# A change to a kernel

A Trainium2 kernel in raw Bass. Each change is traced through the code before it is run; then its result is given, and at the end why.

## The inputs

From the reference program:

~~~python
kernel_name = 'mk_decoder_postln_d1_seqx_r8_0e14db'
~~~

The reference program's inputs, by name, type and shape:

~~~text
x: float32 [32, 56, 128]
ctx_1024: float32 [32, 1500, 128]
L0_attn_w_attn: float32 [128, 384]
L0_attn_b_attn: float32 [384]
L0_attn_w_proj: float32 [128, 128]
L0_attn_b_proj: float32 [128]
L0_xattn_wq: float32 [128, 128]
L0_xattn_wk: float32 [128, 128]
L0_xattn_wv: float32 [128, 128]
L0_xattn_wo: float32 [128, 128]
L0_xattn_rel_bias: float32 [32, 16]
L0_ffn_w1_w: float32 [512, 128]
L0_ffn_w1_s: float32 [512]
L0_ffn_w2_w: float32 [512, 128]
L0_ffn_w2_s: float32 [512]
L0_ffn_h1_w: float32 [512, 512]
L0_ffn_h1_s: float32 [512]
L0_ffn_h2_w: float32 [512, 512]
L0_ffn_h2_s: float32 [512]
L0_ffn_w3_w: float32 [128, 512]
L0_ffn_w3_s: float32 [128]
~~~

## The kernel

This version passes the check below. Parts that the changes do not touch are left out, as marked.

~~~python
from contextlib import ExitStack
import numpy as np
import concourse.bass as bass
from concourse import mybir
F32 = mybir.dt.float32
BF16 = mybir.dt.bfloat16
ALU = mybir.AluOpType
ACT = mybir.ActivationFunctionType
AX = mybir.AxisListType
B, T, C, S = 32, 56, 128, 1500
H, DH = 16, 8
HID = 512
P = 128
EPS = 1e-5
TOK = B * T
GB = 8
NG = B // GB
GT = GB * T
TT = 2 * T
NTG = GT // TT
PAIRS = H // 2
SLOTS = 6
KRUNS = (3, 2, 1)
QPART = (0, 0, 0, 1, 1, 2)
ROWS = 2 * SLOTS * DH
C_ROW = ROWS
M_ROW = ROWS + 3
AUG = ROWS + 6
HT = H * T
HALF = HT // 2
ST = -(-S // P)
CH = 500
NCH = S // CH
RING = 3
BODY = 6
TRIPS = 4
NEAR = 146
URANGE = NEAR + T - 1
VG = 6
A_COLS, B_COLS = 3 * T, 2 * T
PIECES = 5
MASKED = -10000000000.0
LOWEST = -3.0e38
def st_rows(j):
    return min(P, S - j * P)
class Shared:
    pass
def stack_k(sp, d, m, u, signal):
    r = u % RING
    for a in range(2):
        row = a * SLOTS * DH
        for parts in KRUNS:
            sp.dma_start(m.kst[row:row + parts * DH, r, :, :],
                         d["kparts"][r, a, 0:parts, :, :].rearrange("i (e p) s -> (i e) p s", e=DH)).then_inc(signal, 16)
            row += parts * DH
def stack_q(sp, d, m, n, u, signal):
    for a in range(2):
        sp.dma_start(m.qst[a * SLOTS * DH:(a + 1) * SLOTS * DH, u % RING, :, a * T:(a + 1) * T],
                     d["qslots"][a, :, :, bass.ds(n * T, T)].rearrange(
                         "i (e p) t -> (i e) p t", e=DH)).then_inc(signal, 16)
def self_attention_block(nc, d, m):
    with ExitStack() as ctx:
        sem = lambda n: ctx.enter_context(nc.semaphore("sa_" + n))
        sb = lambda n, sh, dt=F32: ctx.enter_context(nc.sbuf_tensor(n, sh, dt))
        xt = m.xh[:, 0, :]
        qt, kt, at, qrest = (m.xh[:, i, :].rearrange("p (g n) -> p g n", g=NG) for i in (1, 2, 3, 4))
        res = m.x1[:, :, :].rearrange("p (g i) c -> p g i c", g=NG)
        wqkv, wproj, wq = sb("wqkv", [C, 3 * C]), sb("wproj", [C, C]), sb("wq", [C, C])
        bqk, bv, bproj, mask = sb("bqk", [C, 2]), sb("bv", [T, C]), sb("bproj", [TT, C]), sb("mask", [T, T])
        v = sb("v", [T, NG, GB, C])
        sc = sb("sc", [T, NG, GB, T])
        x1t = qt
        pt = at[0:T, :, :]
        smx, ssum, srec = sb("smx", [T, NG, GB]), sb("ssum", [T, NG, GB]), sb("srec", [T, NG, GB])
        stats, mv = sb("stats", [TT, NG, NTG, 6]), sb("mv", [TT, NG, NTG, 2])
        sd, rstd = sb("sd", [TT, NG, NTG]), sb("rstd", [TT, NG, NTG])
        qpart = sb("qpart", [C, 3, TOK], BF16)
# ... lines 78 to 84 left out
        wk, kpart = sb("wk0", [C, C]), sb("kpart0", [C, 3, S], BF16)
        ps = ctx.enter_context(nc.psum_tensor("sa_ps", [P, 8, 512], F32))
# ... lines 87 to 95 left out
        s_wk, s_kp, s_kf, s_kr, s_kw, s_kl = (sem(n) for n in ("wk", "kp", "kf", "kr", "kw", "kl"))
        block = ctx.enter_context(nc.Block())
        K_AT, K_BANK = {0: 0, 3: 1, 5: 2}, (6, 6, 2)
        NEAR_AT = {6: 0, 7: 1}
        def schedule(stages):
            number = {"pt": 2, "x1": 4, 6: 5}
            for tau in range(NG + 5):
                yield tau, "start"
                for st in stages:
                    if 0 <= tau - number.get(st, st) < NG:
                        yield tau - number.get(st, st), st
        NLD = 16 * 9
        @block.sync
        def _(sp):
            sp.dma_start(rel[:, :], d["rel_bias"]).then_inc(s_ur, 16)
            sp.dma_start(onehot[:, :], d["onehot"]).then_inc(s_ur, 16)
            sp.dma_start(wk[:, :], d["wk"]).then_inc(s_wk, 16)
            sp.dma_start(ctxt[0], d["ctxT"][0:C, :]).then_inc(s_cx[0], 16)
            for dst, src in ((wqkv, d["w_attn"]), (bqk, d["b_qk"]), (wproj, d["w_proj"]),
                             (wq, d["wq"]), (mask, d["mask"])):
                sp.dma_start(dst[:, :], src).then_inc(s_ld, 16)
            sp.dma_start(xt, d["xT"]).then_inc(s_ld, 16)
            sp.dma_start(bv[:, :], d["b_v"].broadcast_to([T, C])).then_inc(s_ld, 16)
            sp.dma_start(bproj[:, :], d["b_proj"].broadcast_to([TT, C])).then_inc(s_ld, 16)
            sp.dma_start(m.ident[:, :], d["ident"]).then_inc(s_ld, 16)
            sp.dma_start(m.x1[:, :, :], d["x"].rearrange("(i p) c -> p i c", p=TT)).then_inc(s_xn, 16)
            sp.dma_start(far[:, :], d["rel_bias"][31:32, :]).then_inc(s_far, 16)
            sp.wait_ge(s_ue, 1)
            sp.dma_start(d["skew"], u_sb[:, :].unsqueeze(1).broadcast_to([H, T, URANGE])).then_inc(s_ud, 16)
            sp.dma_start(ctxt[1], d["ctxT"][C:2 * C, :]).then_inc(s_cx[1], 16)
            sp.wait_ge(s_mem, 2)
            sp.dma_start(m.kst[ROWS:AUG, :, :, :].rearrange("k r p (a s) -> k (r p a) s", a=2),
                         ones[:, :].unsqueeze(1).broadcast_to([AUG - ROWS, 2 * RING * PAIRS, S // 2])).then_inc(s_kz, 16)
            sp.wait_ge(s_fd, 4)
            for r in range(RING):
                sp.dma_start(m.qst[C_ROW:C_ROW + 3, r, :, :].rearrange("i p c -> i (p c)"),
                             c_parts[:, :, :]).then_inc(s_kz, 16)
            sp.wait_ge(s_ud, 16)
            skewed = d["skew"].rearrange("(p a) t u -> a p (t u)", a=2)
            for a in range(2):
                src = skewed[a][:, T - 1:T - 1 + T * (URANGE - 1)].rearrange("p (t u) -> t p u", t=T)
                sp.dma_start(m.near_nat[a * T:(a + 1) * T, :, :], src[:, :, 0:NEAR]).then_inc(s_un, 16)
            for n in range(RING):
                sp.wait_ge(s_kr, 3 * n + 3)
                if n == 0:
                    sp.dma_start(ctxt[0], d["ctxT"][2 * C:3 * C, :]).then_inc(s_cx[2], 16)
                for i in range(3):
                    sp.dma_start(d["kparts"][n, :, i, :, :], kpart[:, i, :]).then_inc(s_kw, 16)
                sp.wait_ge(s_kw, 48 * (n + 1))
                stack_k(sp, d, m, n, s_kl)
            for g in range(NG):
                sp.wait_ge(s_q3, g + 1)
                for slot, i in enumerate(QPART):
                    sp.dma_start(d["qslots"][:, slot, :, g * GT:(g + 1) * GT],
                                 qpart[:, i, g * GT:(g + 1) * GT]).then_inc(m.s_qd[g], 16)
                if g == 0:
                    sp.wait_ge(m.s_qd[0], 16 * SLOTS)
                    for n in range(RING):
                        stack_q(sp, d, m, n, n, s_ql)
            sp.wait_ge(s_ql, 32 * RING)
            sp.wait_ge(s_kz, 16 * (1 + RING))
            sp.wait_ge(s_kl, 96 * RING)
        @block.gpsimd
        def _(pool):
            nc.gpsimd.memset(m.qst[:, :, :, :], 0.0).then_inc(s_mem, 1)
            nc.gpsimd.memset(ones[:, :], 1.0).then_inc(s_mem, 1)
            nc.gpsimd.memset(eps[:, :], EPS).then_inc(s_xb, 1)
            for n in range(RING):
                pool.wait_ge(s_kf, 3 * n + 3)
                nc.gpsimd.tensor_tensor(kpart[:, 1, :], k_left, kpart[:, 0, :], ALU.subtract).then_inc(s_kr, 1)
                pool.wait_ge(s_kr, 3 * n + 1)
                nc.gpsimd.tensor_tensor(k_left, k_left, kpart[:, 0, :], ALU.subtract).then_inc(s_kr, 1)
                pool.wait_ge(s_kr, 3 * n + 2)
                nc.gpsimd.tensor_tensor(kpart[:, 2, :], k_left, kpart[:, 1, :], ALU.subtract).then_inc(s_kr, 1)
                if n == 0:
                    pool.wait_ge(s_ld, NLD)
                    pool.wait_ge(s_xn, 16)
                    nc.gpsimd.tensor_tensor(m.x1[:, :, :], m.x1[:, :, :],
                                            bproj[:, :].unsqueeze(1).broadcast_to([TT, NG * NTG, C]),
                                            ALU.add).then_inc(s_xb, 1)
                    pool.wait_ge(s_xb, 2)
            pool.wait_ge(s_kr, 3 * RING)
            nc.gpsimd.memset(m.vals[:, :, :, :], 1.0).then_inc(s_mem, 1)
# ... lines 179 to 272 left out
        def _(act):
            for g, st in schedule((5, 0, 3, 1, 4, 6)):
                if st == "start" and g in K_AT:
                    n = K_AT[g]
                    if n:
                        act.wait_ge(s_kw, 48 * n)
                        act.wait_ge(s_kr, 3 * n)
                    for c in range(NCH):
                        act.wait_ge(s_kp, 3 * n + c + 1)
                        cols, src = slice(c * CH, (c + 1) * CH), ps[:, K_BANK[n] + c % 2, 0:CH]
                        nc.scalar.copy(kpart[:, 0, cols], src)
                        nc.scalar.copy(k_left[:, cols], src).then_inc(s_kf, 1)
                if (g, st) == (0, "start"):
                    act.wait_ge(s_ld, NLD)
                if st == 0:
                    act.wait_ge(s_q, g + 1)
                    nc.scalar.activation(qt[:, g, :], ps[:, 0, 0:GT], ACT.Identity, bias=bqk[:, 0:1]).then_inc(s_qe, 1)
                if st == 1:
                    act.wait_ge(s_sub, g + 1)
                    nc.scalar.activation(sc[:, g, :, :], sc[:, g, :, :], ACT.Exp).then_inc(s_e, 1)
                if st == 3:
                    act.wait_ge(s_o, g + 1)
                    nc.scalar.copy(at[:, g, :], ps[:, 6, 0:GT]).then_inc(s_oe, 1)
                if st == 4:
                    act.wait_ge(s_var, g + 1)
                    act.wait_ge(s_xb, 1)
                    nc.scalar.activation(sd[:, g, :], mv[:, g, :, 1], ACT.Sqrt, bias=eps[:, 0:1]).then_inc(s_sd, 1)
                if st == 5:
                    act.wait_ge(s_x1t, g + 1)
                    nc.scalar.copy(x1t[:, g, :], ps[:, 1, 0:GT]).then_inc(s_x1e, 1)
                if st == 6:
                    act.wait_ge(s_qx, g + 1)
                    nc.scalar.copy(qpart[:, 0, g * GT:(g + 1) * GT], ps[:, 0, 0:GT]).then_inc(s_q1, 1)
        @block.vector
        def _(dve):
            count = [0]
            def link(ins):
                count[0] += 1
                ins.then_inc(s_ch, 1)
                dve.wait_ge(s_ch, count[0])
# ... lines 313 to 315 left out
            for g, st in schedule((2, 0, 1, "pt", 4, 6, "x1")):
# ... lines 317 to 354 left out
                if st == 2:
                    dve.wait_ge(s_e, g + 1)
                    link(nc.vector.tensor_reduce(ssum[:, g, :], scg, AX.X, ALU.add))
                    link(nc.vector.reciprocal(srec[:, g, :], ssum[:, g, :]))
                    nc.vector.tensor_tensor(scg, scg, bc(srec), ALU.mult).then_inc(s_p, 1)
                if st == "pt":
                    dve.wait_ge(s_pt, g + 1)
                    nc.vector.tensor_copy(pt[:, g, :], ps[0:T, 5, 0:GT]).then_inc(s_pte, 1)
                if st == 4:
                    dve.wait_ge(s_y, g + 1)
                    dve.wait_ge(s_xb, 2)
                    nc.vector.tensor_tensor(res[:, g, :, :].rearrange("p i c -> p (i c)"), ps[0:TT, 7, :],
                                            res[:, g, :, :].rearrange("p i c -> p (i c)"),
                                            ALU.add).then_inc(s_ye, 1)
                    dve.wait_ge(s_ye, g + 1)
                    for i in range(NTG):
# ... lines 371 to 382 left out
                if st == 6:
                    q = lambda i: qpart[:, i, g * GT:(g + 1) * GT]
                    dve.wait_ge(s_q1, g + 1)
                    nc.vector.tensor_tensor(qrest[:, g, :], ps[:, 0, 0:GT], q(0), ALU.subtract).then_inc(s_qr, 1)
                    dve.wait_ge(s_qr, g + 1)
                    link(nc.vector.tensor_copy(q(1), qrest[:, g, :]))
                    nc.vector.tensor_tensor(q(2), qrest[:, g, :], q(1), ALU.subtract).then_inc(s_q3, 1)
def cross_attention_block(nc, d, m):
    with ExitStack() as ctx:
        sem = lambda n: ctx.enter_context(nc.semaphore("ca_" + n))
        sb = lambda n, sh, dt=F32: ctx.enter_context(nc.sbuf_tensor(n, sh, dt))
        wk, wv = sb("wk", [C, C]), sb("wv", [C, C])
        sel = sb("sel", [P, 2, P])
        ctxt = sb("ctxt", [C, RING, S])
        k_left, kpart = sb("k_left", [C, S]), sb("kpart", [C, 3, S], BF16)
        e_sb = sb("e_sb", [P, RING, HT])
        near_out = sb("near_out", [TT, 2, NEAR])
        cmax, nmax = sb("cmax", [TT, 2, 1 + NCH, PAIRS]), sb("nmax", [TT, PAIRS])
        nmp, nm_left = sb("nmp", [PAIRS, 3, TT], BF16), sb("nm_left", [PAIRS, TT])
        x_sb, den, rec = sb("x_sb", [P, PIECES * T]), sb("den", [P, PIECES * T]), sb("rec", [P, PIECES * T])
        max_ps = ctx.enter_context(nc.psum_tensor("max_ps", [P, 2, 512], F32))
        st_ps = ctx.enter_context(nc.psum_tensor("st_ps", [P, 2, 2, 512], F32))
        pv_ps = ctx.enter_context(nc.psum_tensor("pv_ps", [P, 512], F32))
        misc = ctx.enter_context(nc.psum_tensor("misc", [P, 512], F32))
        s_w = sem("w")
        s_ctx = [sem(f"ctx{r}") for r in range(RING)]
        s_kw, s_q = [sem(f"kw{i}") for i in range(3)], [sem(f"q{r}") for r in range(RING)]
        s_kl = [sem(f"kl{r}") for r in range(RING)]
        s_md = [sem(f"md{r}") for r in range(2)]
        s_mx, s_st, s_kp, s_vp, s_nt, s_pv, s_dn = (sem(n) for n in ("mx", "st", "kp", "vp", "nt", "pv", "dn"))
        s_k1, s_kf, s_k2, s_ve, s_ex, s_xr, s_nr, s_dr = (
            sem(n) for n in ("k1", "kf", "k2", "ve", "ex", "xr", "nr", "dr"))
        s_kr, s_k3, s_np = sem("kr"), sem("k3"), sem("np")
        s_mr, s_nb, s_nm, s_rc, s_xh = (sem(n) for n in ("mr", "nb", "nm", "rc", "xh"))
        block = ctx.enter_context(nc.Block())
        def batch(g, u):
            return BODY * g + u
        def run(iteration):
            def whole(eng):
                for b in range(FIRST, 2):
                    iteration(0, b)
                with eng.Fori(0, TRIPS) as g:
                    for k in range(BODY):
                        iteration(g, 2 + k)
                for b in range(2 + BODY * TRIPS, B + 1):
                    iteration(0, b)
            return whole
        def filled(g, n, ring, step):
            return BODY // ring * step * g + step * (n // ring + 1)
        def later(g, n):
            return not isinstance(g, int) or RING <= n < B
        def wait(eng, s, v):
            if not isinstance(v, int) or v > 0:
                eng.wait_ge(s, v)
        def live(g, n):
            return not isinstance(g, int) or 0 <= n < B
        FIRST = -2
        M0 = 6
        CHUNKS = PAIRS * NCH
        MISC = {0: ("k", 0, 3), 1: ("k", 1, 3), 2: ("k", 2, 3), 3: ("den", 0, -1),
                4: ("v", 0, 1), 5: ("v", 1, 1), 6: ("nmt", 0, 1), 7: ("v", 2, 1)}
        NM, K1, K2, REC_A, REC_B, XH = M0 - 1, 3, 6, 4, 5, 7
        def max_items(g, u, j):
            for i in range(2):
                lag, n = (1, 2 * (j + ST - M0) + i) if j < M0 else (2, 2 * (j - M0) + i)
                if live(g, u + lag):
                    yield lag, n, n // PAIRS, n % PAIRS
        def misc_user(g, u, j):
            user = MISC.get(j)
            return user if user and (later if user[0] == "k" else live)(g, u + user[2]) else None
        def misc_free(pe, g, u, j):
            for back in range(1, 4 * ST):
                uu, jj = u + (j - back) // ST, (j - back) % ST
                user = misc_user(g, uu, jj)
                if user:
# ... lines 458 to 463 left out
                    else:
                        pe.wait_ge(s_dr if kind == "den" else s_nr, n + 1)
                    return
        @block.tensor
        def _(pe):
            def scores(g, u, j):
                if j == 0:
                    pe.wait_ge(s_md[u % 2], filled(g, u, 2, 48))
                wait(pe, s_ex, batch(g, u) * ST + j - 1)
                K = st_rows(j)
                for p in range(PAIRS):
                    mm = nc.tensor.matmul(st_ps[0:K, j % 2, p // 4, (p % 4) * TT:(p % 4 + 1) * TT],
                                          m.kst[0:AUG, u % RING, p, j * P:j * P + K],
                                          m.qst[0:AUG, u % RING, p, :],
                                          start=True, stop=True)
                mm.then_inc(s_st, 1)
# ... lines 480 to 490 left out
            def values(g, u, j):
# ... lines 492 to 496 left out
                K = st_rows(j)
# ... lines 498 to 510 left out
            def iteration(g, u):
                for j in range(ST):
                    if live(g, u):
                        scores(g, u, j)
                    chunks = list(max_items(g, u, j))
                    if chunks:
                        max_chunk(g, u, chunks[0])
                    pv = (g, u - 1, ST - 2 + j) if j < 2 else (g, u, j - 2)
                    if live(g, pv[1]):
                        values(*pv)
                    if chunks:
                        max_chunk(g, u, chunks[1])
                    user = misc_user(g, u, j)
                    if not user:
                        continue
                    kind, part, lag = user
                    if isinstance(g, int) and u == -1:
                        pe.wait_ge(s_w, 16 * 4)
                    misc_free(pe, g, u, j)
                    n, r = batch(g, u + lag), (u + lag) % RING
                    if kind in ("k", "v") and part == 0:
                        pe.wait_ge(s_ctx[r], filled(g, u + lag, RING, 16))
                    if kind == "k":
                        nc.tensor.matmul(misc[:, 0:CH], wk[:, :], ctxt[:, r, part * CH:(part + 1) * CH],
                                         start=True, stop=True).then_inc(s_kp, 1)
                    if kind == "v":
                        for i in range(4):
                            t = 4 * part + i
                            mm = nc.tensor.matmul(misc[0:st_rows(t), i * C:(i + 1) * C],
                                                  ctxt[:, r, t * P:t * P + st_rows(t)], wv[:, :],
                                                  start=True, stop=True)
                        mm.then_inc(s_vp, 1)
                    if kind == "den":
                        pe.wait_ge(s_xr, n + 1)
                        nc.tensor.matmul(misc[:, 0:A_COLS], sel[:, 0, :], x_sb[:, 0:A_COLS], start=True, stop=True)
                        nc.tensor.matmul(misc[:, A_COLS:A_COLS + B_COLS], sel[:, 1, :],
                                         x_sb[:, A_COLS:A_COLS + B_COLS], start=True, stop=True).then_inc(s_dn, 1)
                    if kind == "nmt":
                        pe.wait_ge(s_nm, n + 1)
                        nc.tensor.transpose(misc[0:PAIRS, 0:TT], nmax[:, :], m.ident[0:TT, 0:TT]).then_inc(s_nt, 1)
            run(iteration)(pe)
        @block.vector
        def _(dve):
            def iteration(g, u):
                b = batch(g, u)
                for j in range(ST):
                    if j < 2 and live(g, u):
                        dve.wait_ge(s_st, b * ST + j + 1)
                        if j == 0:
                            t, near = st_ps[:, 0, :, 0:HALF], m.near_t0[:, :].rearrange("p (a c) -> p a c", a=2)
                        else:
                            t = st_ps[0:NEAR - P, 1, :, 0:HALF].rearrange("p a (h t) -> p a h t", t=T)
                            t = t[:, :, :, T - NEAR + P:T]
                            near = m.near_t1[:, :].rearrange("p (a h t) -> p a h t", a=2, t=T)
                            near = near[:, :, :, T - NEAR + P:T]
                        nc.vector.tensor_tensor(t, t, near, ALU.add).then_inc(s_nb, 1)
                    for lag, n, c, p in max_items(g, u, j):
                        dve.wait_ge(s_mx, (b + lag) * CHUNKS + n + 1)
                        r = (u + lag) % 2
                        ins = nc.vector.tensor_reduce(cmax[:, r, c, p:p + 1],
                                                      max_ps[0:TT, n % 2, (NEAR if c == 0 else 0):CH],
                                                      AX.X, ALU.max)
                        if c == 0:
                            ins = nc.vector.tensor_tensor_reduce(
                                out=near_out[:, n % 2, :], in0=max_ps[0:TT, n % 2, 0:NEAR], in1=m.near_nat[:, p, :],
                                scale=1.0, scalar=LOWEST, op0=ALU.add, op1=ALU.max, accum_out=cmax[:, r, NCH, p:p + 1])
                        ins.then_inc(s_mr, 1)
                    if j == NM and live(g, u + 1):
                        dve.wait_ge(s_mr, (b + 2) * CHUNKS)
                        wait(dve, s_nt, b + 1)
                        nc.vector.tensor_reduce(nmax[:, :], cmax[:, (u + 1) % 2, :, :].rearrange("q c p -> q p c"),
                                                AX.X, ALU.max, negate=True).then_inc(s_nm, 1)
                    if live(g, u - 1):
                        if j == REC_A:
                            dve.wait_ge(s_dr, b)
                            nc.vector.reciprocal(rec[:, 0:A_COLS], den[:, 0:A_COLS]).then_inc(s_rc, 1)
                        if j == REC_B:
                            nc.vector.reciprocal(rec[:, A_COLS:A_COLS + B_COLS],
                                                 den[:, A_COLS:A_COLS + B_COLS]).then_inc(s_rc, 1)
                        if j == XH:
                            dve.wait_ge(s_rc, 2 * b)
                            nc.vector.tensor_tensor(m.xh[:, :, bass.ds((b - 1) * T, T)],
                                                    x_sb[:, :].rearrange("p (i t) -> p i t", i=PIECES),
                                                    rec[:, :].rearrange("p (i t) -> p i t", i=PIECES),
                                                    ALU.mult).then_inc(s_xh, 1)
            run(iteration)(dve)
        @block.scalar
        def _(act):
            def v_copy(n, u, c):
                act.wait_ge(s_vp, 3 * n + c + 1)
                src = misc[:, :].rearrange("p (i n) -> p i n", i=4)
                dst = m.vals[:, u % 2, 4 * c:4 * c + 4, :]
                parts = ((P, 0, 4),) if c < 2 else ((P, 0, 3), (st_rows(ST - 1), 3, 4))
                for K, a, z in parts:
                    nc.scalar.copy(dst[0:K, a:z, 0:128].rearrange("p i (g n) -> p i g n", g=4)[:, :, :, 0:24],
                                   src[0:K, a:z, 0:96].rearrange("p i (g n) -> p i g n", g=4))
                    ins = nc.scalar.copy(
                        dst[0:K, a:z, 128:192].rearrange("p i (g n) -> p i g n", g=2)[:, :, :, 0:16],
                        src[0:K, a:z, 96:128].rearrange("p i (g n) -> p i g n", g=2))
                ins.then_inc(s_ve, 1)
            def iteration(g, u):
                b = batch(g, u)
                for j in range(ST):
                    if live(g, u):
                        w = b * ST + j
                        if j < 2:
                            act.wait_ge(s_nb, 2 * b + j + 1)
                        act.wait_ge(s_st, w + 1)
                        wait(act, s_pv, w - RING + 1)
                        K = st_rows(j)
                        nc.scalar.activation(e_sb[0:K, j % RING, :].rearrange("p (a c) -> p a c", a=2),
                                             st_ps[0:K, j % 2, :, 0:HALF], ACT.Exp).then_inc(s_ex, 1)
                    if j == 1 and live(g, u - 1):
                        act.wait_ge(s_pv, b * ST)
                        wait(act, s_xh, b - 1)
                        nc.scalar.copy(x_sb[:, :], pv_ps[:, 0:PIECES * T]).then_inc(s_xr, 1)
                    user = misc_user(g, u, j)
                    if user:
                        kind, part, lag = user
                        n = batch(g, u + lag)
                        if kind == "k":
                            act.wait_ge(s_kp, 3 * (n - RING) + part + 1)
                            if part == 0:
                                wait(act, s_k3, n - RING)
                            cols = slice(part * CH, (part + 1) * CH)
                            nc.scalar.copy(k_left[:, cols], misc[:, 0:CH]).then_inc(s_kf, 1)
                        if kind == "v":
                            v_copy(n, u + lag, part)
                        if kind == "den":
                            act.wait_ge(s_dn, n + 1)
                            nc.scalar.copy(den[:, :], misc[:, 0:PIECES * T]).then_inc(s_dr, 1)
                        if kind == "nmt":
                            act.wait_ge(s_nt, n + 1)
                            if live(g, u):
                                act.wait_ge(s_md[u % 2], filled(g, u, 2, 48))
                            nc.scalar.copy(nmp[:, 0, :], misc[0:PAIRS, 0:TT])
                            nc.scalar.copy(nm_left[:, :], misc[0:PAIRS, 0:TT]).then_inc(s_nr, 1)
                    if j == K1 and later(g, u + 3):
                        act.wait_ge(s_kf, 3 * (b + 1))
                        wait(act, s_kw[0], 16 * b)
                        nc.scalar.copy(kpart[:, 0, :], k_left[:, :]).then_inc(s_k1, 1)
                    if j == K2 and later(g, u + 3):
                        act.wait_ge(s_kr, b + 1)
                        wait(act, s_kw[1], 16 * b)
                        nc.scalar.copy(kpart[:, 1, :], k_left[:, :]).then_inc(s_k2, 1)
            run(iteration)(act)
        @block.gpsimd
        def _(pool):
            def iteration(g, u):
                b = batch(g, u)
                if later(g, u + 3):
                    pool.wait_ge(s_k1, b + 1)
                    nc.gpsimd.tensor_tensor(k_left[:, :], k_left[:, :], kpart[:, 0, :],
                                            ALU.subtract).then_inc(s_kr, 1)
                if live(g, u + 1):
                    done = 3 * (b + 1)
                    pool.wait_ge(s_nr, b + 2)
                    if later(g, u + 3):
                        pool.wait_ge(s_kr, b + 1)
                    nc.gpsimd.tensor_tensor(nmp[:, 1, :], nm_left[:, :], nmp[:, 0, :],
                                            ALU.subtract).then_inc(s_np, 1)
                    pool.wait_ge(s_np, done + 1)
                    nc.gpsimd.tensor_tensor(nm_left[:, :], nm_left[:, :], nmp[:, 0, :],
                                            ALU.subtract).then_inc(s_np, 1)
                    pool.wait_ge(s_np, done + 2)
                    nc.gpsimd.tensor_tensor(nmp[:, 2, :], nm_left[:, :], nmp[:, 1, :],
                                            ALU.subtract).then_inc(s_np, 1)
                    pool.wait_ge(s_np, done + 3)
                if later(g, u + 3):
                    pool.wait_ge(s_k2, b + 1)
                    wait(pool, s_kw[2], 16 * b)
                    nc.gpsimd.tensor_tensor(kpart[:, 2, :], k_left[:, :], kpart[:, 1, :],
                                            ALU.subtract).then_inc(s_k3, 1)
                    pool.wait_ge(s_k3, b + 1)
            run(iteration)(pool)
        @block.sync
        def _(sp):
            def load_ctx(n, u):
                sp.dma_start(ctxt[:, u % RING, :], d["ctxT"][bass.ds(n * C, C), :]).then_inc(s_ctx[u % RING], 16)
            def store_k(u, i):
                sp.dma_start(d["kparts"][u % RING, :, i, :, :], kpart[:, i, :]).then_inc(s_kw[i], 16)
            def iteration(g, u):
                b = batch(g, u)
                if later(g, u + 2):
                    sp.wait_ge(s_st, b * ST)
                    stack_q(sp, d, m, b + 2, u + 2, s_q[(u + 2) % RING])
                    for i in range(3):
                        sp.wait_ge(s_kw[i], 16 * b)
                    stack_k(sp, d, m, u + 2, s_kl[(u + 2) % RING])
                if later(g, u + 3):
                    sp.wait_ge(s_k1, b + 1)
                    store_k(u + 3, 0)
                if live(g, u + 1):
                    sp.wait_ge(s_np, 3 * (b + 2))
                    for i in range(3):
                        sp.dma_start(m.qst[M_ROW + i:M_ROW + i + 1, (u + 1) % RING, :, :],
                                     nmp[:, i, :]).then_inc(s_md[(u + 1) % 2], 16)
                if live(g, u + 4):
                    if live(g, u + 1):
                        sp.wait_ge(s_vp, 3 * (b + 2))
                    load_ctx(b + 4, u + 4)
                if later(g, u + 3):
                    sp.wait_ge(s_k2, b + 1)
                    store_k(u + 3, 1)
                if later(g, u + 3):
                    sp.wait_ge(s_k3, b + 1)
                    store_k(u + 3, 2)
            for dst, src in ((wk, d["wk"]), (wv, d["wv"])):
                sp.dma_start(dst[:, :], src).then_inc(s_w, 16)
            for i in range(2):
                sp.dma_start(sel[:, i, :], d["sel"][i]).then_inc(s_w, 16)
            for n in range(2):
                load_ctx(n, n)
            for g in range(NG):
                sp.wait_ge(m.s_qd[g], 16 * SLOTS)
            sp.dma_start(m.wo[:, :, :], d["wo"]).then_inc(m.s_wo, 16)
            run(iteration)(sp)
            sp.wait_ge(s_xh, B)
def ffn_block(nc, d, m):
    KC = HID // P
    with ExitStack() as ctx:
        sem = lambda n: ctx.enter_context(nc.semaphore("ff_" + n))
        sb = lambda n, sh, dt=F32: ctx.enter_context(nc.sbuf_tensor(n, sh, dt))
        w1, w2, w3 = sb("w1", [C, HID]), sb("w2", [C, HID]), sb("w3", [P, KC, C])
        h1, h2 = sb("h1", [P, KC, HID]), sb("h2", [P, KC, HID])
        scales, s3 = sb("scales", [P, 4, KC]), sb("s3", [TT, C])
        res, x2 = sb("f_res", [TT, NG, NTG, C]), sb("x2", [TT, NG, NTG, C])
# ... lines 738 to 742 left out
        ps = ctx.enter_context(nc.psum_tensor("ff_ps", [P, 8, 512], F32))
        s_ld, s_y, s_ye, s_var, s_sd, s_x2, s_t, s_te = (sem(n) for n in ("ld", "y", "ye", "var", "sd", "x2", "t", "te"))
        s_mm, s_g, s_u, s_h1, s_h2, s_y3, s_y3e = (sem(n) for n in ("mm", "g", "u", "h1", "h2", "y3", "y3e"))
        s_out, s_o, s_ch, s_eps = (sem(n) for n in ("out", "o", "ch", "eps"))
        block = ctx.enter_context(nc.Block())
        NLD = 16 * 10
        BANKS = 6
# ... lines 750 to 753 left out
        def bank(n):
            return 2 + n % BANKS
        Y_BANK = (0, 7, 6, 5)
        def free(pe, n):
            if n < BANKS and bank(n) in Y_BANK:
                pe.wait_ge(s_ye, Y_BANK.index(bank(n)) + 1)
            if n >= BANKS:
                kind, g, o, w = items[n - BANKS]
                s = {("in", 0): s_g, ("in", 1): s_u, ("h1", 0): s_h1, ("h2", 0): s_h2}[kind, w]
                pe.wait_ge(s, g * KC + o + 1)
        @block.sync
        def _(sp):
            for dst, src in ((w1, "w1"), (w2, "w2")):
                sp.dma_start(dst[:, :], d[src]).then_inc(s_ld, 16)
            for dst, src in ((w3, "w3"), (h1, "h1"), (h2, "h2")):
                sp.dma_start(dst[:, :, :], d[src].rearrange("(k p) n -> p k n", p=P)).then_inc(s_ld, 16)
            for i in range(4):
                sp.dma_start(scales[:, i, :], d["scales"][i]).then_inc(s_ld, 16)
            sp.dma_start(s3[:, :], d["s3"].broadcast_to([TT, C])).then_inc(s_ld, 16)
            for g in range(NG):
                sp.wait_ge(s_o, g + 1)
                sp.dma_start(d["out"][g * GT:(g + 1) * GT, :].rearrange("(i p) c -> p i c", p=TT),
                             out[:, g, :, :]).then_inc(s_out, 16)
            sp.wait_ge(s_out, 16 * NG)
        @block.gpsimd
        def _(pool):
            nc.gpsimd.memset(eps[:, :], EPS).then_inc(s_eps, 1)
        @block.tensor
        def _(pe):
            def project(g):
                for i in range(NTG):
                    t0 = g * GT + i * TT
                    for k in range(PIECES):
                        mm = nc.tensor.matmul(ps[0:TT, Y_BANK[g], i * C:(i + 1) * C], m.xh[:, k, t0:t0 + TT], m.wo[:, k, :],
                                              start=(k == 0), stop=(k == PIECES - 1))
                mm.then_inc(s_y, 1)
            def transposes(g):
                pe.wait_ge(s_x2, g + 1)
                if g:
                    pe.wait_ge(s_te, g)
                for i in range(NTG):
                    mm = nc.tensor.transpose(ps[:, 1, i * TT:(i + 1) * TT], x2[:, g, i, :], m.ident[0:TT, 0:TT])
                mm.then_inc(s_t, 1)
            def product(n):
                kind, g, o, w = items[n]
                free(pe, n)
                if kind == "in":
                    pe.wait_ge(s_te, g + 1)
                    mm = nc.tensor.matmul(ps[:, bank(n), 0:GT], (w1, w2)[w][:, o * P:(o + 1) * P], x2t[:, g, :],
                                          start=True, stop=True)
                else:
                    weights, src, s = (h1, ha, s_u) if kind == "h1" else (h2, hb, s_h1)
                    pe.wait_ge(s, (g + 1) * KC)
                    for k in range(KC):
                        mm = nc.tensor.matmul(ps[:, bank(n), 0:GT], weights[:, k, o * P:(o + 1) * P], src[:, k, g, :],
                                              start=(k == 0), stop=(k == KC - 1))
                mm.then_inc(s_mm, 1)
            pe.wait_ge(m.s_wo, 16)
            for g in range(NG):
                project(g)
            transposes(0)
            pe.wait_ge(s_ld, NLD)
            for g in range(NG):
                for n in range(2 * KC * g, 2 * KC * (g + 1)):
                    product(n)
                    if n == 2 * KC * g + KC and g + 1 < NG:
                        transposes(g + 1)
            for n in range(2 * KC * NG, len(items)):
                product(n)
            for g in range(NG):
                pe.wait_ge(s_h2, (g + 1) * KC)
                if g >= 2:
                    pe.wait_ge(s_y3e, g - 1)
                for i in range(NTG):
                    for k in range(KC):
                        mm = nc.tensor.matmul(ps[0:TT, g % 2, i * C:(i + 1) * C], ha[:, k, g, i * TT:(i + 1) * TT],
                                              w3[:, k, :], start=(k == 0), stop=(k == KC - 1))
                mm.then_inc(s_y3, 1)
        @block.scalar
        def _(act):
            act.wait_ge(s_eps, 1)
            def deviation(g, last=0):
                act.wait_ge(s_var, last + g + 1)
                nc.scalar.activation(sd[:, g, :], mv[:, g, :, 1], ACT.Sqrt, bias=eps[:, 0:1]).then_inc(s_sd, 1)
            def transposed(g):
                act.wait_ge(s_t, g + 1)
                nc.scalar.copy(x2t[:, g, :], ps[:, 1, 0:GT]).then_inc(s_te, 1)
            deviation(0)
            transposed(0)
            for g in range(1, NG):
                deviation(g)
            act.wait_ge(s_ld, NLD)
            for g in range(NG):
                for o in range(KC):
                    n = number["in", g, o, 0]
                    act.wait_ge(s_mm, n + 1)
                    if g * KC + o >= 2:
                        act.wait_ge(s_u, g * KC + o - 1)
                    nc.scalar.activation(gate[:, o % 2, :], ps[:, bank(n), 0:GT], ACT.Silu,
                                         scale=scales[:, 0, o:o + 1]).then_inc(s_g, 1)
                    if o == KC // 2 and g + 1 < NG:
                        transposed(g + 1)
            for kind, row, dst, s in (("h1", 2, hb, s_h1), ("h2", 3, ha, s_h2)):
                for g in range(NG):
                    for o in range(KC):
                        n = number[kind, g, o, 0]
                        act.wait_ge(s_mm, n + 1)
                        nc.scalar.activation(dst[:, o, g, :], ps[:, bank(n), 0:GT], ACT.Gelu,
                                             scale=scales[:, row, o:o + 1]).then_inc(s, 1)
            for g in range(NG):
                deviation(g, NG)
        @block.vector
        def _(dve):
            count = [0]
            def link(ins):
                count[0] += 1
                ins.then_inc(s_ch, 1)
                dve.wait_ge(s_ch, count[0])
            def norm(g, dst, done, last=0):
                for i in range(NTG):
                    ins = nc.vector.bn_stats(stats[:, g, i, :], res[:, g, i, :])
                link(ins)
                for i in range(NTG):
                    ins = nc.vector.bn_aggr(mv[:, g, i, :], stats[:, g, i, :])
                ins.then_inc(s_var, 1)
                dve.wait_ge(s_sd, last + g + 1)
                link(nc.vector.reciprocal(rstd[:, g, :], sd[:, g, :]))
                for i in range(NTG):
                    ins = nc.vector.tensor_scalar(dst[:, g, i, :], res[:, g, i, :], mv[:, g, i, 0:1],
                                                  rstd[:, g, i:i + 1], ALU.subtract, ALU.mult)
                ins.then_inc(done, 1)
            def first(g):
                dve.wait_ge(s_y, g + 1)
                nc.vector.tensor_tensor(res[:, g, :, :].rearrange("p i c -> p (i c)"), ps[0:TT, Y_BANK[g], :],
                                        m.x1[:, g * NTG:(g + 1) * NTG, :].rearrange("p i c -> p (i c)"),
                                        ALU.add).then_inc(s_ye, 1)
                dve.wait_ge(s_ye, g + 1)
                norm(g, x2, s_x2)
            for g in range(NG):
                first(g)
            dve.wait_ge(s_ld, NLD)
            for g in range(NG):
                for o in range(KC):
                    n = number["in", g, o, 1]
                    dve.wait_ge(s_mm, n + 1)
                    dve.wait_ge(s_g, g * KC + o + 1)
                    nc.vector.scalar_tensor_tensor(out=ha[:, o, g, :], in0=ps[:, bank(n), 0:GT],
                                                   scalar=scales[:, 1, o:o + 1], in1=gate[:, o % 2, :],
                                                   op0=ALU.mult, op1=ALU.mult).then_inc(s_u, 1)
            for g in range(NG):
                dve.wait_ge(s_y3, g + 1)
                nc.vector.tensor_tensor(y3[:, g % 2, :, :], ps[0:TT, g % 2, :].rearrange("p (i c) -> p i c", i=NTG),
                                        s3[:, :].unsqueeze(1).broadcast_to([TT, NTG, C]), ALU.mult).then_inc(s_y3e, 1)
                dve.wait_ge(s_y3e, g + 1)
                link(nc.vector.tensor_tensor(res[:, g, :, :], y3[:, g % 2, :, :], x2[:, g, :, :], ALU.add))
                norm(g, out, s_o, NG)
def build(nc, d):
    with ExitStack() as ctx:
        sb = lambda n, sh, dt=F32: ctx.enter_context(nc.sbuf_tensor(n, sh, dt))
        m = Shared()
        m.s_qd = [ctx.enter_context(nc.semaphore(f"qd{g}")) for g in range(NG)]
        m.s_wo = ctx.enter_context(nc.semaphore("wo_ready"))
        m.wo = sb("wo_sb", [P, PIECES, C])
        m.ident = sb("ident_sb", [P, P])
        m.x1 = sb("x1", [TT, NG * NTG, C])
        m.xh = sb("xh", [P, PIECES, TOK])
        with ExitStack() as inner:
            ib = lambda n, sh, dt=F32: inner.enter_context(nc.sbuf_tensor(n, sh, dt))
            m.near_nat = ib("near_nat", [TT, PAIRS, NEAR])
            m.near_t0, m.near_t1 = ib("near_t0", [P, HT]), ib("near_t1", [NEAR - P, HT])
            m.kst, m.qst = ib("kst", [P, RING, PAIRS, S], BF16), ib("qst", [P, RING, PAIRS, TT], BF16)
            m.vals = ib("vals", [P, 2, ST, 32 * VG])
            self_attention_block(nc, d, m)
            cross_attention_block(nc, d, m)
        ffn_block(nc, d, m)
def _bucket_start():
    return [1, 2, 3, 4, 5, 6, 7, 8, 12, 16, 23, 32, 46, 64, 91]
def _onehot():
    starts = _bucket_start()
    out = np.zeros((32, URANGE), np.float32)
    for u in range(URANGE):
        r = u - (T - 1)
        out[(16 if r > 0 else 0) + sum(abs(r) >= x for x in starts), u] += 1.0
        out[31, u] -= 1.0
    return out
def _selectors():
    out = np.zeros((2, P, P), np.float32)
    for q in range(4):
        out[0, 32 * q + 31, 32 * q:32 * q + 32] = 1.0
        for r in (q % 2, q % 2 + 2):
            out[1, 32 * r + 31, 32 * q:32 * q + 32] = 1.0
    return out
def _by_pair(w):
    return np.asarray(w).reshape(C, PAIRS, 2, DH).transpose(0, 2, 3, 1).reshape(C, C)
def _wo_pieces(wo):
    out = np.zeros((P, PIECES, C), wo.dtype)
    rows = wo.reshape(H, DH, C)
    for q in range(4):
        for k in range(3):
            out[32 * q + 8 * k:32 * q + 8 * k + 8, k] = rows[3 * q + k]
        for k in range(2):
            out[32 * q + 8 * k:32 * q + 8 * k + 8, 3 + k] = rows[12 + 2 * (q % 2) + k]
    return out
def kernel(x, ctx_1024, L0_attn_w_attn, L0_attn_b_attn, L0_attn_w_proj, L0_attn_b_proj, L0_xattn_wq, L0_xattn_wk,
           L0_xattn_wv, L0_xattn_wo, L0_xattn_rel_bias, L0_ffn_w1_w, L0_ffn_w1_s, L0_ffn_w2_w, L0_ffn_w2_s,
           L0_ffn_h1_w, L0_ffn_h1_s, L0_ffn_h2_w, L0_ffn_h2_s, L0_ffn_w3_w, L0_ffn_w3_s):
    import concourse.bacc as _bacc
    from concourse.bass_utils import run_bass_kernel_spmd as _run
    x, ctx = np.asarray(x), np.asarray(ctx_1024)
    flat = x.reshape(TOK, C)
    b_attn = np.asarray(L0_attn_b_attn)
    arrays = {
        "x": flat, "xT": flat.T, "ctxT": ctx.transpose(0, 2, 1).reshape(B * C, S),
        "w_attn": L0_attn_w_attn, "b_qk": b_attn[0:2 * C].reshape(2, C).T, "b_v": b_attn[2 * C:].reshape(1, C),
        "w_proj": L0_attn_w_proj, "b_proj": np.asarray(L0_attn_b_proj).reshape(1, C),
        "mask": np.where(np.tril(np.ones((T, T), bool)), 0.0, MASKED).astype(np.float32),
        "wq": _by_pair(L0_xattn_wq), "wk": _by_pair(L0_xattn_wk), "wv": L0_xattn_wv, "wo": _wo_pieces(np.asarray(L0_xattn_wo)),
        "rel_bias": L0_xattn_rel_bias, "onehot": _onehot(), "ident": np.eye(P, dtype=np.float32),
        "sel": _selectors(),
        "w1": np.asarray(L0_ffn_w1_w).T, "w2": np.asarray(L0_ffn_w2_w).T, "h1": np.asarray(L0_ffn_h1_w).T,
        "h2": np.asarray(L0_ffn_h2_w).T, "w3": np.asarray(L0_ffn_w3_w).T,
        "scales": np.stack([np.asarray(a).reshape(HID // P, P).T
                            for a in (L0_ffn_w1_s, L0_ffn_w2_s, L0_ffn_h1_s, L0_ffn_h2_s)]),
        "s3": np.asarray(L0_ffn_w3_s).reshape(1, C),
    }
    nc = _bacc.Bacc("TRN2", target_bir_lowering=False, num_devices=1)
    ins, d = {}, {}
    for name, a in arrays.items():
        a = np.ascontiguousarray(a)
        ins[f"in_{name}"] = a
        d[name] = nc.dram_tensor(f"in_{name}", a.shape, mybir.dt.from_np(a.dtype), kind="ExternalInput").ap()
    d["out"] = nc.dram_tensor("out", (TOK, C), F32, kind="ExternalOutput").ap()
    d["skew"] = nc.dram_tensor("skew", (H, T, URANGE), F32, kind="Internal").ap()
    d["qslots"] = nc.dram_tensor("qslots", (2, SLOTS, C // 2, TOK), BF16, kind="Internal").ap()
    d["kparts"] = nc.dram_tensor("kparts", (RING, 2, 3, C // 2, S), BF16, kind="Internal").ap()
    build(nc, d)
    r = _run(nc, [ins], core_ids=[0])
    return np.asarray(r.results[0]["out"]).reshape(B, T, C)
~~~

## The check

Each version is built for the chip and then run in the instruction-level simulator with its race detector on. The run must end, and the outputs must be finite and agree with the reference within bounds. A version can fail by a data race, a semaphore race, a deadlock, NaN or inf, wrong values, a read of memory that it has not written, or a refusal by the build. The simulator fills memory that was never written with NaN and refuses most reads of bytes that still belong to an earlier tile.

## Change 1, to the kernel above

~~~diff
--- before.py
+++ after.py
@@ -63,7 +63,8 @@
         sem = lambda n: ctx.enter_context(nc.semaphore("sa_" + n))
         sb = lambda n, sh, dt=F32: ctx.enter_context(nc.sbuf_tensor(n, sh, dt))
         xt = m.xh[:, 0, :]
-        qt, kt, at, qrest = (m.xh[:, i, :].rearrange("p (g n) -> p g n", g=NG) for i in (1, 2, 3, 4))
+        qt = m.xh[:, 1, :].rearrange("p (g n) -> p g n", g=NG)
+        kt, at, qrest = (sb(n, [C, NG, GT]) for n in ("kt", "at", "qrest"))
         res = m.x1[:, :, :].rearrange("p (g i) c -> p g i c", g=NG)
         wqkv, wproj, wq = sb("wqkv", [C, 3 * C]), sb("wproj", [C, C]), sb("wq", [C, C])
         bqk, bv, bproj, mask = sb("bqk", [C, 2]), sb("bv", [T, C]), sb("bproj", [TT, C]), sb("mask", [T, T])
@@ -400,11 +401,12 @@
         cmax, nmax = sb("cmax", [TT, 2, 1 + NCH, PAIRS]), sb("nmax", [TT, PAIRS])
         nmp, nm_left = sb("nmp", [PAIRS, 3, TT], BF16), sb("nm_left", [PAIRS, TT])
         x_sb, den, rec = sb("x_sb", [P, PIECES * T]), sb("den", [P, PIECES * T]), sb("rec", [P, PIECES * T])
+        own, x_own = sb("own", [P, PIECES]), sb("x_own", [P, PIECES * T])
         max_ps = ctx.enter_context(nc.psum_tensor("max_ps", [P, 2, 512], F32))
         st_ps = ctx.enter_context(nc.psum_tensor("st_ps", [P, 2, 2, 512], F32))
         pv_ps = ctx.enter_context(nc.psum_tensor("pv_ps", [P, 512], F32))
         misc = ctx.enter_context(nc.psum_tensor("misc", [P, 512], F32))
-        s_w = sem("w")
+        s_w, s_own = sem("w"), sem("own")
         s_ctx = [sem(f"ctx{r}") for r in range(RING)]
         s_kw, s_q = [sem(f"kw{i}") for i in range(3)], [sem(f"q{r}") for r in range(RING)]
         s_kl = [sem(f"kl{r}") for r in range(RING)]
@@ -412,8 +414,8 @@
         s_mx, s_st, s_kp, s_vp, s_nt, s_pv, s_dn = (sem(n) for n in ("mx", "st", "kp", "vp", "nt", "pv", "dn"))
         s_k1, s_kf, s_k2, s_ve, s_ex, s_xr, s_nr, s_dr = (
             sem(n) for n in ("k1", "kf", "k2", "ve", "ex", "xr", "nr", "dr"))
-        s_kr, s_k3, s_np = sem("kr"), sem("k3"), sem("np")
-        s_mr, s_nb, s_nm, s_rc, s_xh = (sem(n) for n in ("mr", "nb", "nm", "rc", "xh"))
+        s_kr, s_k3, s_np, s_ro = sem("kr"), sem("k3"), sem("np"), sem("ro")
+        s_mr, s_nb, s_nm, s_rc, s_xo, s_xh = (sem(n) for n in ("mr", "nb", "nm", "rc", "xo", "xh"))
         block = ctx.enter_context(nc.Block())
         def batch(g, u):
             return BODY * g + u
@@ -588,11 +590,14 @@
                             nc.vector.reciprocal(rec[:, A_COLS:A_COLS + B_COLS],
                                                  den[:, A_COLS:A_COLS + B_COLS]).then_inc(s_rc, 1)
                         if j == XH:
-                            dve.wait_ge(s_rc, 2 * b)
-                            nc.vector.tensor_tensor(m.xh[:, :, bass.ds((b - 1) * T, T)],
-                                                    x_sb[:, :].rearrange("p (i t) -> p i t", i=PIECES),
-                                                    rec[:, :].rearrange("p (i t) -> p i t", i=PIECES),
-                                                    ALU.mult).then_inc(s_xh, 1)
+                            dve.wait_ge(s_ro, b)
+                            nc.vector.tensor_tensor(x_own[:, :], x_sb[:, :], rec[:, :], ALU.mult).then_inc(s_xo, 1)
+                        if j == XH + 1:
+                            dve.wait_ge(s_xo, b)
+                            for i, (lo, hi) in enumerate(((0, A_COLS), (A_COLS, A_COLS + B_COLS))):
+                                nc.vector.tensor_reduce(m.xh[:, i, bass.ds((b - 1) * T, T)],
+                                                        x_own[:, lo:hi].rearrange("p (i t) -> p t i", t=T),
+                                                        AX.X, ALU.add).then_inc(s_xh, 1)
             run(iteration)(dve)
         @block.scalar
         def _(act):
@@ -622,7 +627,7 @@
                                              st_ps[0:K, j % 2, :, 0:HALF], ACT.Exp).then_inc(s_ex, 1)
                     if j == 1 and live(g, u - 1):
                         act.wait_ge(s_pv, b * ST)
-                        wait(act, s_xh, b - 1)
+                        wait(act, s_xo, b - 1)
                         nc.scalar.copy(x_sb[:, :], pv_ps[:, 0:PIECES * T]).then_inc(s_xr, 1)
                     user = misc_user(g, u, j)
                     if user:
@@ -656,12 +661,20 @@
             run(iteration)(act)
         @block.gpsimd
         def _(pool):
+            pool.wait_ge(s_own, 16)
             def iteration(g, u):
                 b = batch(g, u)
                 if later(g, u + 3):
                     pool.wait_ge(s_k1, b + 1)
                     nc.gpsimd.tensor_tensor(k_left[:, :], k_left[:, :], kpart[:, 0, :],
                                             ALU.subtract).then_inc(s_kr, 1)
+                if live(g, u - 1):
+                    pool.wait_ge(s_rc, 2 * b)
+                    nc.gpsimd.tensor_tensor(rec[:, :].rearrange("p (i t) -> p i t", t=T),
+                                            rec[:, :].rearrange("p (i t) -> p i t", t=T),
+                                            own[:, :].unsqueeze(2).broadcast_to([P, PIECES, T]),
+                                            ALU.mult).then_inc(s_ro, 1)
+                    pool.wait_ge(s_ro, b)
                 if live(g, u + 1):
                     done = 3 * (b + 1)
                     pool.wait_ge(s_nr, b + 2)
@@ -719,13 +732,14 @@
                 sp.dma_start(dst[:, :], src).then_inc(s_w, 16)
             for i in range(2):
                 sp.dma_start(sel[:, i, :], d["sel"][i]).then_inc(s_w, 16)
+            sp.dma_start(own[:, :], d["own"]).then_inc(s_own, 16)
             for n in range(2):
                 load_ctx(n, n)
             for g in range(NG):
                 sp.wait_ge(m.s_qd[g], 16 * SLOTS)
             sp.dma_start(m.wo[:, :, :], d["wo"]).then_inc(m.s_wo, 16)
             run(iteration)(sp)
-            sp.wait_ge(s_xh, B)
+            sp.wait_ge(s_xh, 2 * B)
 def ffn_block(nc, d, m):
     KC = HID // P
     with ExitStack() as ctx:
@@ -783,9 +797,9 @@
             def project(g):
                 for i in range(NTG):
                     t0 = g * GT + i * TT
-                    for k in range(PIECES):
-                        mm = nc.tensor.matmul(ps[0:TT, Y_BANK[g], i * C:(i + 1) * C], m.xh[:, k, t0:t0 + TT], m.wo[:, k, :],
-                                              start=(k == 0), stop=(k == PIECES - 1))
+                    for k in range(2):
+                        mm = nc.tensor.matmul(ps[0:TT, Y_BANK[g], i * C:(i + 1) * C], m.xh[:, k, t0:t0 + TT],
+                                              m.wo[:, k, :], start=(k == 0), stop=(k == 1))
                 mm.then_inc(s_y, 1)
             def transposes(g):
                 pe.wait_ge(s_x2, g + 1)
@@ -913,10 +927,10 @@
         m = Shared()
         m.s_qd = [ctx.enter_context(nc.semaphore(f"qd{g}")) for g in range(NG)]
         m.s_wo = ctx.enter_context(nc.semaphore("wo_ready"))
-        m.wo = sb("wo_sb", [P, PIECES, C])
+        m.wo = sb("wo_sb", [P, 2, C])
         m.ident = sb("ident_sb", [P, P])
         m.x1 = sb("x1", [TT, NG * NTG, C])
-        m.xh = sb("xh", [P, PIECES, TOK])
+        m.xh = sb("xh", [P, 2, TOK])
         with ExitStack() as inner:
             ib = lambda n, sh, dt=F32: inner.enter_context(nc.sbuf_tensor(n, sh, dt))
             m.near_nat = ib("near_nat", [TT, PAIRS, NEAR])
@@ -945,14 +959,20 @@
     return out
 def _by_pair(w):
     return np.asarray(w).reshape(C, PAIRS, 2, DH).transpose(0, 2, 3, 1).reshape(C, C)
-def _wo_pieces(wo):
-    out = np.zeros((P, PIECES, C), wo.dtype)
+def _wo_rows(wo):
+    out = np.zeros((P, 2, C), wo.dtype)
     rows = wo.reshape(H, DH, C)
     for q in range(4):
         for k in range(3):
-            out[32 * q + 8 * k:32 * q + 8 * k + 8, k] = rows[3 * q + k]
+            out[32 * q + 8 * k:32 * q + 8 * k + 8, 0] = rows[3 * q + k]
         for k in range(2):
-            out[32 * q + 8 * k:32 * q + 8 * k + 8, 3 + k] = rows[12 + 2 * (q % 2) + k]
+            out[32 * q + 8 * k:32 * q + 8 * k + 8, 1] = rows[12 + 2 * (q % 2) + k]
+    return out
+def _own():
+    out = np.zeros((P, PIECES), np.float32)
+    for row in range(P):
+        for i in range(PIECES):
+            out[row, i] = row % 32 // 8 == (i if i < 3 else i - 3)
     return out
 def kernel(x, ctx_1024, L0_attn_w_attn, L0_attn_b_attn, L0_attn_w_proj, L0_attn_b_proj, L0_xattn_wq, L0_xattn_wk,
            L0_xattn_wv, L0_xattn_wo, L0_xattn_rel_bias, L0_ffn_w1_w, L0_ffn_w1_s, L0_ffn_w2_w, L0_ffn_w2_s,
@@ -967,9 +987,9 @@
         "w_attn": L0_attn_w_attn, "b_qk": b_attn[0:2 * C].reshape(2, C).T, "b_v": b_attn[2 * C:].reshape(1, C),
         "w_proj": L0_attn_w_proj, "b_proj": np.asarray(L0_attn_b_proj).reshape(1, C),
         "mask": np.where(np.tril(np.ones((T, T), bool)), 0.0, MASKED).astype(np.float32),
-        "wq": _by_pair(L0_xattn_wq), "wk": _by_pair(L0_xattn_wk), "wv": L0_xattn_wv, "wo": _wo_pieces(np.asarray(L0_xattn_wo)),
+        "wq": _by_pair(L0_xattn_wq), "wk": _by_pair(L0_xattn_wk), "wv": L0_xattn_wv, "wo": _wo_rows(np.asarray(L0_xattn_wo)),
         "rel_bias": L0_xattn_rel_bias, "onehot": _onehot(), "ident": np.eye(P, dtype=np.float32),
-        "sel": _selectors(),
+        "sel": _selectors(), "own": _own(),
         "w1": np.asarray(L0_ffn_w1_w).T, "w2": np.asarray(L0_ffn_w2_w).T, "h1": np.asarray(L0_ffn_h1_w).T,
         "h2": np.asarray(L0_ffn_h2_w).T, "w3": np.asarray(L0_ffn_w3_w).T,
         "scales": np.stack([np.asarray(a).reshape(HID // P, P).T
~~~

### Trace

1. Hunks in order.
- Self-attention: `kt, at, qrest` leave `m.xh` slices 2 to 4 and become SBUF tensors `[C, NG, GT]`, allocated first in that block. `qt` stays in slice 1.
- Cross-attention: new `own` [128, 5] and `x_own` [128, 280]; new semaphores `s_own`, `s_ro`, `s_xo`.
- DVE: the product goes to `x_own` at j = 7; two reductions into `m.xh` follow at j = 8.
- ACT: the `x_sb` copy waits on `s_xo` in place of `s_xh`.
- Pool: a start wait on `s_own`, and `rec` is multiplied by `own`.
- SP: loads `own`; the last wait becomes `2 * B`.
- FFN and host: two pieces in `project`, `m.wo` and `m.xh`; `_wo_rows`, `_own`.

2. Space. `m.xh` falls from 35840 to 14336 bytes per partition, `m.wo` from 2560 to 1024. Self-attention gains 3 × 7168 = 21504, a net change of −1536. Cross-attention gains about 1140 and loses 23040. Nothing grows.

3. Handles. `at[0:T, :, :]`, `at[:, g, :]` and `qrest[:, g, :]` index a three-dimensional tensor of the same shape as the former view. The printed uses fit. The uses of `kt` are in left-out lines.

4. Arithmetic. For row 32q + 8k + e, the old projection used piece k for head 3q + k and piece 3 + k for the last heads; other entries of `wo` were zero. `_own` is 1 where `row % 32 // 8` equals k for i = k and for i = 3 + k. The sums over pieces 0–2 and 3–4 keep exactly those entries, and `_wo_rows` puts the weights in slices 0 and 1. The view `"p (i t) -> p t i"` of 168 and 112 columns gives t = 56 with 3 and 2 terms. The values agree.

5. Does the new Pool wait close a cycle? At b = 1, Pool waits `s_rc` ≥ 2; DVE supplies both increments at j = 4 and 5 after `s_dr` ≥ 1, from ACT at j = 3. DVE's `wait_ge(s_ro, b)` comes at j = 7. Pool first passes `s_k1` ≥ b + 1, which ACT gives at j = 3. ACT at j = 6 needs `s_kr` ≥ b + 1, issued ahead of the new multiply. At j = 5 DVE needs `s_nt` ≥ b + 1, from iteration b − 1. At b = 32 `later` is false, `live(g, 31)` holds, and Pool needs 64, which DVE reaches. For u ≤ 0 the block is skipped, so `s_ro` counts 1, 2, … 32. No cycle.

6. `rec` and `x_own`. Pool's in-place multiply follows both reciprocals through `s_rc`; DVE reads after `s_ro`. The reductions read after `wait_ge(s_xo, b)`. The rewrite of `x_own` at b + 1 comes after `s_ro`, which followed reciprocals that DVE issued after those reductions. ACT rewrites `x_sb` only after `s_xo` ≥ b − 1, when the product that read it has finished. `s_xh` ends at 2 × 32 = 64, matching the final wait. These close.

7. Legality. Pool touches `rec` and `own`, both SBUF. The reductions run along the free dimension on VectorE. j = 8 is inside `ST` = 12.

8. Who else owns the bytes of `own` when it is loaded? The self-attention tensors are released when that block's stack closes, and the cross-attention tensors take their place from the same base. But `qpart` may still be read: SP issues the `qslots` stores for g = 0 to 3, waits `m.s_qd[0]` only, and ends on `s_ql`, `s_kz` and `s_kl`. None of these waits for `m.s_qd[1]` to `[3]`. Those waits stand in the next block, after the loads of `wk`, `wv`, `sel`, now `own`, and `ctxt` 0 and 1. So any load before them must miss `qpart`.

9. Offsets from the common base, before the change. `wqkv` 1536, `wproj` 512, `wq` 512, `bqk` 8, `bv` 512, `bproj` 512, `mask` 224: 3816. `v` 16384 gives 20200; `sc` 7168 gives 27368; three statistics of 128 give 27752; `stats` 384, `mv` 128, `sd` and `rstd` 64 each give 28392. `qpart` takes 10752: 28392 to 39144. The early loads take `wk`, `wv`, `sel` (0 to 2048) and two `ctxt` slots (to 14048). These miss it.

10. After the change, 21504 bytes come first, so `qpart` is at 49896 to 60648. The left-out lines 78 to 84 come after it. Cross-attention: 2048 + `ctxt` 18000 = 20048; `k_left` 6000: 26048; `kpart` 9000: 35048; `e_sb` 10752: 45800; `near_out` 1168: 46968; `cmax` 256: 47224; `nmax` 32: 47256; `nmp` 672: 47928; `nm_left` 448: 48376; `x_sb`, `den`, `rec` 1120 each: 51736. `own` is 51736 to 51756, inside `qpart`, 1840 bytes into its part 0. A few bytes of alignment padding do not move it out.

11. Byte 1840 of part 0 is token 920, in group g = 2 (tokens 896 to 1343). Slots 0, 1 and 2 of `QPART` read part 0, so three stores with `m.s_qd[2]` read these bytes. The load `sp.dma_start(own[:, :], d["own"])` is issued before `sp.wait_ge(m.s_qd[g], 16 * SLOTS)`. Issue from the same queue does not help: the Trainium skill's DMA page says two DMAs are not ordered by sharing an engine or queue, and that the completion semaphore is the order an author has. A late store would send selector bits as q.

12. Other early writers: `den`, `rec` and `x_own` also overlap `qpart`, but their first writes follow scores, which need `s_md` from SP after the `s_qd` waits. Early DVE maxima write only up to 47256, below `qpart`. So `own` is the one exposed load.

13. Weighing: arithmetic, counts and waits of the new chain hold. The unordered pair in step 11 is in the printed lines, with no semaphore between them on any schedule. The one doubt is whether the allocator lays the two blocks out from one base in order, and whether the end of a block waits for DMAs. The forecast is a data race between the `own` load and the `qpart` store of group 2.

Verdict before the run: it fails with a data race (chance of passing: 14 in 100).

### Result

The version failed with a data race.

~~~text
RaceCondition: Single-core race (core 0)
WRITE(own) without proper synchronization with prior op READ(qpart) that updates qd2 to 48, but this WRITE only waited on qd2 >= 0. Both are SDMA packets (numbered per (queue, engine) ring, over the whole run, in the order their producers registered them): prior is packets on HWDGE queue of SP (qSPDynamicHW) engines 0,1 (#71 on engine 0); current is packets on HWDGE queue of SP (qSPDynamicHW) engines 0,1,2,3,4,5,6,7,8,9,10,11,12,13,14,15 (#85 on engine 0): the two DMAs spray these bytes over their engines differently (or the simulator does not know which engine moves which byte of one of them, [cut]
Prior Instruction I-137 :  SP DMACopy out=[dt.bfloat16@qslots_set+230272:[[688128, 2], [1792, 64], [1, 448]]] in=[dt.bfloat16@qpart_set+896:[[5376, 128], [1, 1], [1, 448]]] queue=qSPDynamicHW mode=Copy oob_is_err=True cce_op=AluOpType.bypass single_packet=False ant_dge_precooked=False  update:S[qd2]+=16
Current Instruction I-8180 :  SP DMACopy out=[dt.float32@own_set:[[5, 128], [1, 5]]] in=[dt.float32@in_own_set:[[5, 128], [1, 5]]] queue=qSPDynamicHW mode=Copy oob_is_err=True cce_op=AluOpType.bypass single_packet=False ant_dge_precooked=True  update:S[ca_own]+=16
~~~

## Trying a fix

Step 11 found this fault. WRITE(own), incrementing `ca_own`, is the added load; READ(qpart) at +896, 448 columns, is the group 2 store for slot 2, whose increment takes qd2 to 48. The message is cut. The load must follow the existing `m.s_qd` waits.

~~~diff
--- before.py
+++ after.py
@@ -733,9 +733,9 @@
             for i in range(2):
                 sp.dma_start(sel[:, i, :], d["sel"][i]).then_inc(s_w, 16)
-            sp.dma_start(own[:, :], d["own"]).then_inc(s_own, 16)
             for n in range(2):
                 load_ctx(n, n)
             for g in range(NG):
                 sp.wait_ge(m.s_qd[g], 16 * SLOTS)
+            sp.dma_start(own[:, :], d["own"]).then_inc(s_own, 16)
             sp.dma_start(m.wo[:, :, :], d["wo"]).then_inc(m.s_wo, 16)
             run(iteration)(sp)
~~~

All 24 `qslots` stores have completed before SP issues the moved load, so none can still read `qpart`. Pool still waits for 16 on `s_own`; the `m.s_qd` waits depend only on stores already issued, so no cycle appears. Counts and space stay unchanged. The other early loads end at 14048, and early compute writes end at 48376, below `qpart` at 49896. A hidden fault in the new Pool and DVE chain or in left-out lines is the remaining risk. Chance of passing: 88 in 100.

The patched version passed the check.

The pass confirms that loading `own` after all four `m.s_qd` waits cures the race and closes no cycle in the simulator; the patched version was not run on a chip. No change line is given up, only the load's overlap with those waits. The bytes of `own` lie in group 2's columns, so the wait for group 3 is more than this pair needs, but it already stood there. Allocating `own` before `ctxt` would also keep it below `qpart`.

## Why change 1 failed

The deciding rule is on the Trainium skill's DMA page: nothing orders DMAs across engines, and the completion semaphore gives the order. Before the change no load issued ahead of the `m.s_qd` loop reached `qpart`: they ended at 14048 and it began at 28392. A chip could store selector bits as q; how often is not known.

The trace in hindsight. Steps 8 to 11 decided it: the missing `m.s_qd` waits, then the byte offsets that put `own` inside `qpart`, group 2. Of the three stores that step 11 allows, the message names the third. Step 11's reason is too strict for this pair: within one ring, a later packet's write does come after an earlier packet's read. Sharing the SP queue does not help here because the message puts the store on engines 0 and 1 and the load on engines 0 to 15, and nothing orders packets across engines. The recount gives the same 28392, 49896, 51736, 1840 and token 920.

Step 13's doubt is settled for this pair: the checker saw the overlap, and no wait at the end of the block ordered it. Step 3 left the uses of `kt` to omitted lines. The patched version's pass supports steps 4 to 7 and 12 in the simulator.

To carry over. When a change moves or adds SBUF tensors in blocks that reuse each other's space, recompute the offsets of every write, by a load or by an engine, that can start before the earlier block's outstanding DMAs are waited for, and check that each misses the bytes those DMAs still read or write, or is ordered after them.
